# A change to a kernel

A Trainium2 kernel in raw Bass. Each change is traced through the code before it is run; then its result is given, and at the end why.

## The inputs

The reference program's inputs, by name, type and shape:

~~~text
x: float32 [4, 256, 256]
ctx_2048: float32 [4, 256, 256]
L0_ffn_gate_w: float32 [64, 256]
L0_ffn_e_bias: float32 [64]
L0_ffn_gate_proj: float32 [64, 176, 256]
L0_ffn_up_proj: float32 [64, 176, 256]
L0_ffn_down_proj: float32 [64, 256, 176]
L0_ffn_shared_gate_w: float32 [352, 256]
L0_ffn_shared_up_w: float32 [352, 256]
L0_ffn_shared_down_w: float32 [256, 352]
~~~

## The kernel

This version passes the check below. Parts that the changes do not touch are left out, as marked.

~~~python
import concourse.bass as bass
from concourse import mybir
from contextlib import ExitStack
def xattn_moe_kernel(
    nc: bass.Bass,
    x: bass.AP,
    ctx_kn: bass.AP,
    gate_kn: bass.AP,
    e_bias: bass.AP,
    w_gu: bass.AP,
    w_down: bass.AP,
    ws_gu: bass.AP,
    ws_down: bass.AP,
    xfw: bass.AP,
    planes: bass.AP,
    out: bass.AP,
):
    fp32, fp32r, bf16, fp16, i32 = mybir.dt.float32, mybir.dt.float32r, mybir.dt.bfloat16, mybir.dt.float16, mybir.dt.int32
    ALU = mybir.AluOpType
    ACT = mybir.ActivationFunctionType
    X = mybir.AxisListType.X
    P = 128
    T, H = x.shape
    BATCH = ctx_kn.shape[0]
    E = gate_kn.shape[1]
    I = w_down.shape[1]
    GU = 2 * I
    C = T // P
    CPB = C // BATCH
    HC = C // 2
    KB = H // P
    TOPK, NGROUP, TOPG = 8, 8, 4
    GSZ = E // NGROUP
    ROW = H + 2 * E
    LN_EPS, FP8_MAX, ACT_EPS, W_EPS, SCALE = 1e-5, 448.0, 1e-4, 1e-6, 2.5
    I0 = I // 2
    IS = ws_down.shape[0]
    SW = [min(P, IS - a) for a in range(0, IS, P)]
    NS = len(SW)
    TH = T // 2
    assert E & (E - 1) == 0
    assert I0 <= P and I % 2 == 0
    MAX_SLOTS = (T * TOPK + E * (P - 1)) // P
    R = 4
    LAST = 4
    CL = C // LAST
    BLOCK = 8
    QUADS = -(-MAX_SLOTS // R)
    AHEAD = R + 2
    COLS = max(R * QUADS + AHEAD, R * (QUADS + 1) + 3)
    HALF = 127.0 / 256.0
    ROUND = 1.5 * 2.0 ** 23
    ctx = ExitStack()
    with ctx:
        def sb(name, shape, dt=fp32):
            return ctx.enter_context(nc.sbuf_tensor(name, shape, dt))
        def sem(name):
            return ctx.enter_context(nc.semaphore(name))
        ident = sb("ident", [P, P])
        ident_bf = sb("ident_bf", [P, P], bf16)
        ones_bf = sb("ones_bf", [P, P], bf16)
        tri_bf = sb("tri_bf", [P, P], bf16)
        trie_bf = sb("trie_bf", [E, 2, E], bf16)
        ones_f = sb("ones_f", [P, P])
        tie = sb("tie", [P, NGROUP, NGROUP])
        iota_row = sb("iota_row", [P, COLS])
        token1 = sb("token1", [P, C])
        pad_row = sb("pad_row", [P, R, ROW])
        token8 = sb("token8", [P, C])
        xc = sb("xc", [P, C * H + BATCH * KB * H])
        x_sb = xc[:, 0:C * H].rearrange("p (c h) -> p c h", c=C)
        c_sb = xc[:, C * H:].rearrange("p (a n) -> p a n", n=H)
        gate_sb = sb("gate_sb", [P, KB, E])
        bias_sb = sb("bias_sb", [P, E])
        sgu_sb = sb("sgu_sb", [P, KB, 2 * IS])
        sd_sb = sb("sd_sb", [P, NS, H])
        stats = sb("stats", [P, C, 6])
        mv = sb("mv", [P, C, 2])
        var_e = sb("var_e", [P, C])
        std = sb("std", [P, C])
        rstd = sb("rstd", [P, C])
        nt = sb("nt", [P, C])
        early = sb("early", [P, 3 * C * H])
        ln = early[:, 0:C * H].rearrange("p (c h) -> p c h", c=C)
# ... lines 85 to 104 left out
        HALF_C = BATCH * KB * H // 2
# ... lines 106 to 123 left out
        cw, dest = cwd[:, :, 0, :], cwd[:, :, 1, :]
# ... lines 125 to 132 left out
        base = sb("base", [P, E])
# ... lines 134 to 136 left out
        posj = sb("posj", [P, C, 8])
# ... lines 138 to 140 left out
        iota_k = sb("iota_k", [P, COLS, TOPK], fp16)
        oh_p = xc[:, 0:C * P * TOPK // 2].bitcast(fp16).rearrange("p (c q k) -> p c q k", c=C, k=TOPK)
        oh_s = early[:, 0:C * 8 * COLS // 2].bitcast(fp16).rearrange("p (c j k) -> p c j k", c=C, k=TOPK)
        oh_j_f = sb("oh_j_f", [P, C * COLS * TOPK // 2])
        oh_j = oh_j_f[:, :].bitcast(fp16).rearrange("p (c j k) -> p c j k", c=C, k=TOPK)
        slot_ge = sb("slot_ge", [E, COLS])
        used_ge = sb("used_ge", [E, E + 1])
        padv = sb("padv", [P, COLS])
        pad_at = sb("pad_at", [P, -(-COLS // R), R])
        idx_tab = sb("idx_tab", [P, COLS], i32)
        slot_tab = sb("slot_tab", [1, 2], i32)
        nth_tab = sb("nth_tab", [1, COLS], i32)
        quad_tab = sb("quad_tab", [1, QUADS + 1, 2, R], i32)
        used_tab = sb("used_tab", [1, E + 1], i32)
        first_tab = sb("first_tab", [1, E + 1], i32)
        sizes = sb("sizes", [1, 2], i32)
        quads_f = sb("quads_f", [1, 2])
        last_used = sb("last_used", [1, 1])
        s_silu = early[:, 3 * C * H - 2 * TH:3 * C * H].rearrange("p (b t) -> p b t", b=2)
        s_up = early_q[:, :].rearrange("p (b t) -> p b t", b=2)
        s_int = sb("s_int", [P, 2 * NS, TH])
        s_out = sb("s_out", [P, 2, H])
        fin = x1
        gu_ring = early_c[:, 0:R * KB * GU].rearrange("p (r n) -> p r n", r=R)
        d_ring = sb("d_ring", [I0, R, 2, H])
        rows = sb("rows", [P, R, ROW])
        wcol = sb("wcol", [P, 2 * R])
        gidx = sb("gidx", [P, R], i32)
        sidx = sb("sidx", [P, 2 * R], i32)
        r_hi = sb("r_hi", [P, 2, KB, P], fp32r)
        r_lo = sb("r_lo", [P, 2, KB, P], fp32r)
        gu_hi = sb("gu_hi", [P, 2, KB * GU], fp32r)
        gu_lo = sb("gu_lo", [P, 2, KB * GU], fp32r)
        silu = early_t[:, 0:2 * I].rearrange("p (b i) -> p b i", b=2)
        inter = early_t[:, 2 * I:4 * I].rearrange("p (b i) -> p b i", b=2)
        iT = early_c[0:I0, R * KB * GU:R * KB * GU + 4 * P].rearrange("p (b s t) -> p b s t", b=2, s=2)
        y = early_cq[:, :].rearrange("p (r h) -> p r h", r=R)
        RANKS = TOPK * H
        s_int_f = s_int[:, :, :].rearrange("p u t -> p (u t)")
        homes = [(early, 3), (xc, 2), (oh_j_f, 2), (s_int_f, 1)]
        back = [home[:, n * RANKS:(n + 1) * RANKS].rearrange("p (k h) -> p k h", k=TOPK) for home, count in homes for n in range(count)]
        bank = [ctx.enter_context(nc.psum_tensor(f"bank{b}", [P, 512], fp32)) for b in range(8)]
        XT, GB, IT, OB = bank[0:2], bank[2:4], bank[4:6], bank[6:8]
        ld_x = [sem(f"ld_x{h}") for h in range(2)]
        ld_c, ld_gate, ld_bias, ld_sh = (sem(n) for n in ("ld_c", "ld_gate", "ld_bias", "ld_sh"))
        cqs_ok, dqq_ok, qs_ok, qv_ok, cq2_ok = (sem(n) for n in ("cqs_ok", "dqq_ok", "qs_ok", "qv_ok", "cq2_ok"))
        made = sem("made")
        dve = sem("dve")
        ln_var, ln_std = sem("ln_var"), sem("ln_std")
        camax_ok, camaxT_ok, cmx_v, cmx_ok, cbc_ok = (sem(n) for n in ("camax_ok", "camaxT_ok", "cmx_v", "cmx_ok", "cbc_ok"))
        cv_ok, cm_ok, cq_ok, t_ok, tx_ok = (sem(n) for n in ("cv_ok", "cm_ok", "cq_ok", "t_ok", "tx_ok"))
        xq_ok, xqT_ps, xqT_ok, att_ps, att_used = (sem(n) for n in ("xq_ok", "xqT_ps", "xqT_ok", "att_ps", "att_used"))
        xf_ok, xfT_ps, xfT_ok, logit_ps, score_ok = (sem(n) for n in ("xf_ok", "xfT_ps", "xfT_ok", "logit_ps", "score_ok"))
        mask_ok, cnt_ps, ntl_ok, cum_ps = (sem(n) for n in ("mask_ok", "cnt_ps", "ntl_ok", "cum_ps"))
        ohs_ok, ohj_ok, ohp_ok = (sem(n) for n in ("ohs_ok", "ohj_ok", "ohp_ok"))
        tab_ps, ge_ok, slot_ps, regs_ok, tabs_ok = (sem(n) for n in ("tab_ps", "ge_ok", "slot_ps", "regs_ok", "tabs_ok"))
        rows_st, cw_ok, zero_ok = sem("rows_st"), sem("cw_ok"), sem("zero_ok")
        sh_fin_v = sem("sh_fin_v")
        sh_gu, sh_act, sh_up, sh_int, sh_out, sh_outc, sh_fin = (
            sem(n) for n in ("sh_gu", "sh_act", "sh_up", "sh_int", "sh_out", "sh_outc", "sh_fin"))
        row_in = [sem(f"row_in{r}") for r in range(R)]
        gu_in = [sem(f"gu_in{r}") for r in range(R)]
        d_in = [sem(f"d_in{r}") for r in range(R)]
        y_st = [sem(f"y_st{r}") for r in range(R)]
        maskT_ps, maskT_ok, rank_ps, rank_free = (sem(n) for n in ("maskT_ps", "maskT_ok", "rank_ps", "rank_free"))
        pool_go = sem("pool_go")
        gu_there, down_there = sem("gu_there"), sem("down_there")
        wcol_ok = sem("wcol_ok")
        gidx_ok = sem("gidx_ok")
        rhi_ok, ghi_ok, glo_ok = sem("rhi_ok"), sem("ghi_ok"), sem("glo_ok")
        rT_ps, rT_ok, gu_ps, silu_ok, inter_ok, iT_ps, iT_ok, out_ps, y_ok = (
            sem(n) for n in ("rT_ps", "rT_ok", "gu_ps", "silu_ok", "inter_ok", "iT_ps", "iT_ok", "out_ps", "y_ok"))
        back_in = [sem(f"back_in{c}") for c in range(C)]
        y_sum, done = sem("y_sum"), sem("done")
        block = ctx.enter_context(nc.Block())
        def chunks(dram, cols=None):
            return dram[0:T, 0:(cols or dram.shape[1])].rearrange("(c p) h -> p c h", p=P)
        ATT_BUFFER = [0, 1, 2, 0, 1, 0, 1, 0]
        ATT_BANKS = [(4, 6), (5, 7), (0, 1)]
        ATT_AFTER = {c: max(d for d in range(c) if ATT_BUFFER[d] == ATT_BUFFER[c])
                     for c in range(C) if ATT_BUFFER[c] in ATT_BUFFER[:c]}
        MADE = 19
        def loop_over_quads(eng, quads, quad):
            with eng.Fori(0, QUADS, BLOCK) as first:
                with eng.If(first < quads):
                    with eng.Fori(first, first + BLOCK, 2) as pair:
                        for n in range(2):
                            i = (pair + n).with_bounds(min_val=0, max_val=QUADS - 1)
                            with eng.If(i < quads):
                                quad(i, n)
        def load_gu(eng, e, r):
            eng.dma_start(gu_ring[:, r, :], w_gu[bass.ds(e, 1), :, :].rearrange("a p n -> (a p) n")).then_inc(gu_in[r], 16)
        def load_down(eng, e, r):
            eng.dma_start(d_ring[:, r, :, :], w_down[bass.ds(e, 1), :, :].rearrange("a (s p) h -> p (a s) h", p=I0)).then_inc(d_in[r], 16)
        def quads_of(eng):
            return eng.value_load(sizes[0:1, 0:1], min_val=1, max_val=QUADS)
        SLOT_ROWS = [(0, COLS), (COLS, COLS), (2 * COLS, E + 1), (2 * COLS + E + 1, E + 1)]
        SHARED = ["u0", "u1", "u2", "d0", "u3", "d1", "u4", "d2", "u5", "d3", "d4", "d5", "d6", "d7"]
        ONE_HOTS_AT = {"u3": [0], "d1": [1, 2], "u4": [3, 4], "d2": [5, 6], "u5": [7]}
        def gather(pool, r):
            pool.wait_ge(rows_st, 48)
            pool.sem_inc(pool_go, 1)
            pool.indirect_dma_start(
                out=rows[:, r, :], out_offset=None, in_=xfw,
                in_offset=bass.IndirectOffsetOnAxis(ap=gidx[:, r:r + 1], axis=0),
                bounds_check=T + R * P - 1, oob_is_err=True).then_inc(row_in[r], 16)
        def add_chunk(pool, c):
            pool.wait_ge(sh_outc, c + 1)
            pool.tensor_tensor(fin[:, c, :], s_out[:, c % 2, :], x1[:, c, :], ALU.add).then_inc(sh_fin, 1)
        def vector_out(v, c):
            v.wait_ge(sh_out, c + 1)
            v.tensor_tensor(fin[:, c, :], OB[c % 2][:, 0:H], x1[:, c, :], ALU.add).then_inc(sh_fin_v, 1)
        def shared_out(act, c):
            act.wait_ge(sh_out, c + 1)
            if c >= 2:
                act.wait_ge(sh_fin, c - 1)
            act.activation(s_out[:, c % 2, :], OB[c % 2][:, 0:H], ACT.Copy).then_inc(sh_outc, 1)
        def rows_high(act, b):
            act.activation(r_hi[:, b, :, :], XT[b][:, 0:H].rearrange("p (k t) -> p k t", k=KB), ACT.Copy).then_inc(rhi_ok, 1)
        def number(eng, register):
            return eng.snap(register, min_val=0, max_val=E - 1)
        def four_registers(eng, name):
            return [eng.alloc_register(f"{name}{r}") for r in range(R)]
        def load_quad(eng, registers, quad, numbers_only=False):
            part = quad_tab[0:1, bass.ds(quad, 1), (1 if numbers_only else 0):2, :]
            eng.load(registers, part.rearrange("p q a r -> p (q a r)"))
        def weights_high(act, nth, b):
            act.activation(gu_hi[:, b:b + 1, :], gu_ring[:, bass.ds(nth % R, 1), :], ACT.Copy).then_inc(ghi_ok, 1)
        def weights_low(v, nth, b, count):
            v.wait_ge(ghi_ok, count)
            v.tensor_tensor(gu_lo[:, b:b + 1, :], gu_ring[:, bass.ds(nth % R, 1), :], gu_hi[:, b:b + 1, :].bitcast(fp32),
                            ALU.subtract).then_inc(glo_ok, 1)
        def rows_low(v, b, count):
            v.wait_ge(rhi_ok, count)
            v.tensor_tensor(r_lo[:, b, :, :], XT[b][:, 0:H].rearrange("p (k t) -> p k t", k=KB), r_hi[:, b, :, :].bitcast(fp32),
                            ALU.subtract).then_inc(rT_ok, 1)
        def copy_weight(v, e, r, place):
            v.tensor_copy(sidx[:, place:place + 1], rows[:, r, bass.ds(e + (H + E), 1)])
            v.tensor_copy(wcol[:, place:place + 1], rows[:, r, bass.ds(e + H, 1)]).then_inc(wcol_ok, 1)
        def combine(v, r, count):
            v.wait_ge(silu_ok, count)
            b = r % 2
            v.tensor_tensor(inter[:, b, :], silu[:, b, :], GB[b][:, I:GU], ALU.mult).then_inc(inter_ok, 1)
        def shared_gate(act, u):
            act.wait_ge(sh_gu, u + 1)
            if u >= 2:
                act.wait_ge(sh_int, u - 1)
            w = SW[u % NS]
            act.activation(s_silu[0:w, u % 2, :], bank[2 + 2 * (u % 2)][0:w, :], ACT.Silu).then_inc(sh_act, 1)
            act.activation(s_up[0:w, u % 2, :], bank[3 + 2 * (u % 2)][0:w, :], ACT.Copy).then_inc(sh_up, 1)
        @block.sync
        def _(sp):
# ... lines 293 to 304 left out
            sp.wait_ge(xf_ok, C)
            sp.dma_start(chunks(xfw, H), xf[:, :, :]).then_inc(rows_st, 16)
            sp.wait_ge(cw_ok, 2)
            sp.dma_start(xfw[0:T, H:ROW].rearrange("(c p) h -> p c h", p=P), cwd[:, :, :, :].rearrange("p c a e -> p c (a e)")).then_inc(rows_st, 16)
            sp.wait_ge(regs_ok, 1)
            def used_expert(n):
                return sp.value_load(used_tab[0:1, bass.ds(n, 1)], min_val=0, max_val=E - 1)
            def first_slot(n):
                return sp.value_load(first_tab[0:1, bass.ds(n, 1)], min_val=1, max_val=MAX_SLOTS)
            def announce(loaded, place, loads, there):
                sp.wait_ge(loaded[place], loads * 16)
                sp.sem_inc(there, 1)
# ... lines 317 to 332 left out
            e, first = used_expert(R), first_slot(1)
            rings = sp.value_load(sizes[0:1, 1:2], min_val=0, max_val=E // R - 1)
            quads = quads_of(sp)
            sp.wait_ge(glo_ok, first)
            load_gu(sp, e, 0)
            with sp.Fori(0, E // R - 1) as i:
                with sp.If(i < rings):
                    e, first = used_expert(i * R + R), first_slot(i * R + 1)
                    for r in range(R):
                        e_next, first_next = used_expert(i * R + (R + r + 1)), first_slot(i * R + (r + 2))
                        sp.wait_ge(glo_ok, first_next)
                        load_gu(sp, e_next, (r + 1) % R)
                        announce(gu_in, r, i + 2, gu_there)
                        sp.wait_ge(out_ps, first)
                        load_down(sp, e, r)
                        announce(d_in, (r - 1) % R, i + (1 if r == 0 else 2), down_there)
                        e, first = e_next, first_next
            announce(gu_in, 0, rings + 2, gu_there)
            announce(d_in, R - 1, rings + 1, down_there)
            for r in range(R):
                sp.wait_ge(y_st[r], quads * 16 + 16)
            for c in range(C):
                sp.dma_start(back[c], planes[c * TOPK * P:(c + 1) * TOPK * P, :].rearrange("(p k) h -> p k h", k=TOPK)).then_inc(back_in[c], 16)
            for c in range(C):
                sp.wait_ge(y_sum, c + 1)
                sp.dma_start(out[c * P:(c + 1) * P, :], fin[:, c, :]).then_inc(done, 16)
            sp.wait_ge(done, 16 * C)
        @block.gpsimd
        def _(pool):
            steps = [0]
            def step(ins):
                steps[0] += 1
                ins.then_inc(made, 1)
            def cut(t, pattern, mult, op, fill):
                pool.affine_select(out=t, in_=t, compare_op=op, fill=fill, base=0, pattern=pattern,
                                   channel_multiplier=mult).then_inc(made, 1)
                steps[0] += 1
            step(pool.memset(ident[:, :], 0.0))
            step(pool.memset(ident_bf[:, :], 0.0))
            step(pool.memset(tri_bf[:, :], 1.0))
            step(pool.memset(trie_bf[:, :, :], 1.0))
            step(pool.memset(tie[:, :, :], 1.0))
            step(pool.memset(ones_bf[:, :], 1.0))
            step(pool.memset(ones_f[:, :], 1.0))
            step(pool.memset(pad_row[:, :, :], 0.0))
            pool.wait_ge(made, steps[0])
            cut(ident[:, :], [[-1, P]], 1, ALU.not_equal, 1.0)
            cut(ident_bf[:, :], [[-1, P]], 1, ALU.not_equal, 1.0)
            cut(tri_bf[:, :], [[1, P]], -1, ALU.is_gt, 0.0)
            cut(trie_bf[:, :, :], [[-1, 2], [1, E]], -1, ALU.is_ge, 0.0)
            cut(tie[:, :, :], [[1, NGROUP], [-1, NGROUP]], 0, ALU.is_gt, 0.0)
            step(pool.iota(iota_row[:, :], pattern=[[1, COLS]], base=0, channel_multiplier=0,
                           allow_small_or_imprecise_dtypes=True))
            step(pool.iota(iota_k[:, :, :], pattern=[[1, COLS], [0, TOPK]], base=0, channel_multiplier=0,
                           allow_small_or_imprecise_dtypes=True))
            step(pool.iota(pad_at[:, :, :], pattern=[[0, -(-COLS // R)], [P, R]], base=T + 1, channel_multiplier=1,
                           allow_small_or_imprecise_dtypes=True))
            step(pool.iota(token1[:, :], pattern=[[P, C]], base=1, channel_multiplier=1,
                           allow_small_or_imprecise_dtypes=True))
            step(pool.iota(token8[:, :], pattern=[[P * TOPK, C]], base=0, channel_multiplier=TOPK,
                           allow_small_or_imprecise_dtypes=True))
            step(pool.iota(pad_row[:, :, H + E:ROW], pattern=[[P, R], [0, E]], base=T * TOPK, channel_multiplier=1,
                           allow_small_or_imprecise_dtypes=True))
            assert steps[0] == MADE
            pool.wait_ge(made, MADE)
            for r in range(R):
                pool.dma_start(planes[TOPK * T + r * P:TOPK * T + (r + 1) * P, :], pad_row[:, r, 0:H]).then_inc(y_st[r], 16)
            pool.wait_ge(cv_ok, C * KB)
            pool.wait_ge(cm_ok, 1)
            pool.tensor_tensor(cv[:, 0:HALF_C], cv[:, 0:HALF_C], cm[:, 0:HALF_C], ALU.add).then_inc(cq_ok, 1)
            pool.wait_ge(cq_ok, 1)
            pool.tensor_tensor(cq_flat[:, 0:HALF_C], cv[:, 0:HALF_C], cm[:, 0:HALF_C], ALU.subtract).then_inc(cq_ok, 1)
            for c in range(C):
                pool.wait_ge(t_ok, KB * (c + 1))
                pool.tensor_tensor(att[:, ATT_BUFFER[c], :], att[:, ATT_BUFFER[c], :], x_sb[:, c, :], ALU.add).then_inc(tx_ok, 1)
            for what in SHARED[:-HC]:
                n = int(what[1])
                if what[0] == "u":
                    pool.wait_ge(sh_act, n + 1)
                    pool.wait_ge(sh_up, n + 1)
                    w = SW[n % NS]
                    pool.tensor_tensor(s_int[0:w, n, :], s_silu[0:w, n % 2, :], s_up[0:w, n % 2, :], ALU.mult).then_inc(sh_int, 1)
                else:
                    add_chunk(pool, n)
# ... lines 417 to 423 left out
            def quad(i, odd):
                for r in range(R):
                    pool.wait_ge(wcol_ok, i * R + (r + 3))
                    pool.wait_ge(gidx_ok, i * R + (r + AHEAD + 1))
                    gather(pool, (r + 2) % R)
                    pool.wait_ge(y_ok, i * R + (r + 1))
                    pool.sem_inc(pool_go, 1)
                    place = odd * R + r
                    pool.indirect_dma_start(
                        out=planes, out_offset=bass.IndirectOffsetOnAxis(ap=sidx[:, place:place + 1], axis=0),
                        in_=y[:, r, :], in_offset=None, bounds_check=TOPK * T + R * P - 1, oob_is_err=True).then_inc(y_st[r], 16)
            loop_over_quads(pool, quads, quad)
            for r in range(R):
                pool.wait_ge(row_in[r], quads * 16 + (32 if r < 2 else 16))
        @block.scalar
        def _(act):
# ... lines 440 to 452 left out
            def second_root(h):
                act.wait_ge(ln_var, 2 + h)
                act.activation(std[:, h * HC:(h + 1) * HC], var_e[:, h * HC:(h + 1) * HC], ACT.Sqrt).then_inc(ln_std, 1)
# ... lines 456 to 510 left out
            def quad(i, odd):
                for r in range(R):
                    act.wait_ge(iT_ps, i * R + (r + 1))
                    act.activation(iT[:, r % 2, :, :], IT[r % 2][0:I0, 0:2 * P].rearrange("p (s t) -> p s t", s=2),
                                   ACT.Copy).then_inc(iT_ok, 1)
                    act.wait_ge(rT_ps, i * R + (r + 3))
                    rows_high(act, r % 2)
                    nth = number(act, nths[r])
                    if r == R - 1:
                        load_quad(act, nths, i + 1, numbers_only=True)
                    act.wait_ge(gu_there, (nth & (E - 1)) + 1)
                    act.wait_ge(gu_ps, i * R + (r + 2))
                    act.activation(silu[:, (r + 1) % 2, :], GB[(r + 1) % 2][:, 0:I], ACT.Silu).then_inc(silu_ok, 1)
                    weights_high(act, nth, (r + 1) % 2)
                    act.wait_ge(y_st[r], i * 16 + 16)
                    act.wait_ge(out_ps, i * R + (r + 1))
                    place = odd * R + r
                    act.activation(y[:, r, :], OB[r % 2][:, 0:H], ACT.Copy, scale=wcol[:, place:place + 1]).then_inc(y_ok, 1)
            loop_over_quads(act, quads, quad)
        @block.vector
        def _(v):
            made_by = [0]
            def step(ins):
                made_by[0] += 1
                ins.then_inc(dve, 1)
            def settle():
                v.wait_ge(dve, made_by[0])
            def norm_stats(src, c0, c1):
                for c in range(c0, c1):
                    step(v.bn_stats(stats[:, c, :], src[:, c, :]))
                settle()
                for c in range(c0, c1):
                    step(v.bn_aggr(mv[:, c, :], stats[:, c, :]))
                settle()
                v.tensor_scalar(var_e[:, c0:c1], mv[:, c0:c1, 1], LN_EPS, None, ALU.add).then_inc(ln_var, 1)
            def norm_rstd(c0, c1, n):
                cs = slice(c0, c1)
                v.wait_ge(ln_var, n)
                v.wait_ge(ln_std, n)
                step(v.reciprocal(rstd[:, cs], std[:, cs]))
                settle()
                step(v.tensor_tensor(nt[:, cs], rstd[:, cs], rstd[:, cs], ALU.mult))
                settle()
                step(v.scalar_tensor_tensor(nt[:, cs], nt[:, cs], -0.5, var_e[:, cs], ALU.mult, ALU.mult))
                settle()
                step(v.scalar_tensor_tensor(rstd[:, cs], nt[:, cs], 1.5, rstd[:, cs], ALU.add, ALU.mult))
                settle()
            def normalise(dst, src, c):
                return v.tensor_scalar(dst[:, c, :], src[:, c, :], mv[:, c, 0:1], rstd[:, c:c + 1],
                                       ALU.subtract, ALU.mult)
            def magnitude(to, of):
                step(v.tensor_scalar(to.bitcast(i32), of.bitcast(i32), 0x7F800000, None, ALU.bitwise_and))
                settle()
                return v.tensor_scalar(to, to, 2.0 ** -6, 1.5 * 2.0 ** 20, ALU.max, ALU.mult)
            def scales(src, floor, mul, div, to):
                step(v.tensor_scalar(div[:, :], src, floor, None, ALU.max))
                settle()
                step(v.reciprocal(mul[:, :], div[:, :]))
                settle()
                v.tensor_scalar(mul[:, :], mul[:, :], FP8_MAX, None, ALU.mult).then_inc(to, 1)
                v.tensor_scalar(div[:, :], div[:, :], 1.0 / FP8_MAX, None, ALU.mult).then_inc(to, 1)
            for h in range(2):
                v.wait_ge(ld_x[h], 16)
# ... lines 574 to 581 left out
            v.tensor_reduce(camax[:, :], c_sb[:, :, :].rearrange("p a (n m) -> p (a n) m", m=P), X, ALU.max,
                            apply_absolute_value=True).then_inc(camax_ok, 1)
            norm_rstd(0, C, 1)
            for c in range(HC):
                step(normalise(ln, x_sb, c))
            v.wait_ge(camaxT_ok, 1)
            v.tensor_reduce(cmx[:, :], bank[0][0:16, 0:P], X, ALU.max).then_inc(cmx_v, 1)
            v.wait_ge(cmx_v, 1)
            v.tensor_scalar(cdiag[:, :], ident[0:16, 0:16], cmx[:, 0:1], None, ALU.mult).then_inc(cmx_ok, 1)
            for c in range(HC, C):
                step(normalise(ln, x_sb, c))
# ... lines 593 to 600 left out
            for h in range(CPB):
                v.tensor_tensor(
                    dqq[:, h::CPB, :, :], dq[:, :].rearrange("p (c k) -> p c k", k=KB)[:, h::CPB, :].unsqueeze(3)
                    .to_broadcast([P, BATCH, KB, KB]), cdq[:, :].rearrange("p (b k n) -> p b k n", b=BATCH, k=KB),
                    ALU.mult).then_inc(dqq_ok, 1)
            step(v.tensor_tensor(qv[:, 0:HC * H].rearrange("p (s n) -> p s n", n=P), ln_seg[:, 0:C, :],
                                 qs[:, 0:C].unsqueeze(2).to_broadcast([P, C, P]), ALU.mult))
            settle()
            for h in range(2):
# ... lines 610 to 619 left out
                v.tensor_tensor(xq[:, h * HC:(h + 1) * HC, :].rearrange("p c n -> p (c n)"), qv[:, es], qm[:, es],
                                ALU.subtract).then_inc(xq_ok, 1)
            v.wait_ge(cm_ok, 1)
            step(v.tensor_tensor(cv[:, HALF_C:], cv[:, HALF_C:], cm[:, HALF_C:], ALU.add))
            settle()
            v.tensor_tensor(cq_flat[:, HALF_C:], cv[:, HALF_C:], cm[:, HALF_C:], ALU.subtract).then_inc(cq2_ok, 1)
            v.wait_ge(dqq_ok, CPB)
            def attend(c):
                v.wait_ge(att_ps, 2 * c + 2)
                v.wait_ge(tx_ok, c + 1)
                for n in range(KB):
                    cols = slice(n * P, (n + 1) * P)
                    ins = v.scalar_tensor_tensor(x1[:, c, cols], bank[ATT_BANKS[ATT_BUFFER[c]][1]][:, cols], dqq[:, c, 1, n:n + 1],
                                                 att[:, ATT_BUFFER[c], cols], ALU.mult, ALU.add)
                    if n == KB - 1:
                        ins.then_inc(att_used, 1)
                    else:
                        step(ins)
# ... lines 638 to 655 left out
            for h in range(2):
# ... lines 657 to 688 left out
                settle()
                v.tensor_tensor(mask_bf[:, cs, :], replaced[:, cs, :], masked[:, cs, :], ALU.not_equal).then_inc(mask_ok, 1)
            v.wait_ge(mask_ok, 2)
            step(v.tensor_tensor(cw, scores[:, :, :], mask_bf[:, :, :], ALU.mult))
# ... lines 693 to 710 left out
            settle()
            v.tensor_tensor(cw, cw, winv[:, :].unsqueeze(2).to_broadcast([P, C, E]), ALU.mult).then_inc(cw_ok, 1)
            v.wait_ge(cum_ps, 1)
            step(v.tensor_scalar(base[:, :], bank[1][:, E:2 * E], float(P), 1.0, ALU.mult, ALU.add))
# ... lines 715 to 717 left out
            v.tensor_tensor(pos[:, :, :], bank[0][:, :].rearrange("p (c e) -> p c e", c=C),
                            base[:, :].unsqueeze(1).to_broadcast([P, C, E]), ALU.add).then_inc(rank_free, 1)
            v.tensor_scalar(slot_ge[:, :], iota_row[0:E, :], cum_col[:, 0:1], None, ALU.is_ge).then_inc(ge_ok, 1)
            v.tensor_scalar(used_ge[:, :], iota_row[0:E, 0:E + 1], cum_col[:, 1:2], None, ALU.is_ge).then_inc(ge_ok, 1)
            settle()
            v.wait_ge(rank_free, 1)
            step(v.tensor_tensor(pos[:, :, :], pos[:, :, :], mask_bf[:, :, :], ALU.mult))
            settle()
            for c in range(C):
                step(v.max(pos8[:, c, :], pos[:, c, :]))
            settle()
            step(v.tensor_scalar(posj[:, :, :], pos8[:, :, :], 1.0 / P, -1.0 / P - HALF, ALU.mult, ALU.add))
            settle()
            step(v.tensor_scalar(posj[:, :, :], posj[:, :, :], ROUND, ROUND, ALU.add, ALU.subtract))
            settle()
            step(v.tensor_copy(posj_h[:, :, :], posj[:, :, :]))
            step(v.tensor_scalar(posp[:, :, :], posj[:, :, :], -float(P), -1.0, ALU.mult, ALU.add))
            settle()
            step(v.tensor_tensor(posp_h[:, :, :], posp[:, :, :], pos8[:, :, :], ALU.add))
            settle()
            def register_tables():
                v.wait_ge(slot_ps, 1)
                expert_ps, nth_ps, used_ps, first_ps = (bank[1][0:1, a:a + n] for a, n in SLOT_ROWS)
                step(v.tensor_scalar(last_used[:, :], nth_ps[:, COLS - 1:COLS], -1.0, None, ALU.add))
                step(v.tensor_scalar(quads_f[:, 1:2], nth_ps[:, COLS - 1:COLS], 1.0 / R, (R - 1.0) / R - 0.375 - 1.0, ALU.mult, ALU.add))
                quad_of = lambda row, lead: row[:, lead:lead + R * (QUADS + 1)].rearrange("p (q r) -> p q r", r=R)
                step(v.tensor_scalar(slot_tab[:, :], expert_ps[:, 0:2], E - 1.0, None, ALU.min))
                step(v.tensor_scalar(quad_tab[:, :, 0, :], quad_of(expert_ps, 2), E - 1.0, None, ALU.min))
                step(v.tensor_scalar(used_tab[:, :], used_ps, E - 1.0, None, ALU.min))
                step(v.tensor_copy(first_tab[:, :], first_ps))
                settle()
                step(v.tensor_scalar(quad_tab[:, :, 1, :], quad_of(nth_ps, 3), last_used[:, 0:1], None, ALU.min))
                step(v.tensor_scalar(nth_tab[:, :], nth_ps, last_used[:, 0:1], None, ALU.min))
                settle()
                v.tensor_scalar(sizes[:, :], quads_f[:, :], ROUND, ROUND, ALU.add, ALU.subtract).then_inc(regs_ok, 1)
                v.wait_ge(regs_ok, 1)
            for c in range(C):
                if c == HC:
                    v.wait_ge(rank_ps, 1)
                    v.tensor_tensor(dest, bank[0][:, :].rearrange("p (c e) -> p c e", c=C),
                                    token8[:, :].unsqueeze(2).to_broadcast([P, C, E]), ALU.add).then_inc(cw_ok, 1)
                    register_tables()
                v.tensor_tensor(oh_s[:, c, :, :], posj_h[:, c, :].unsqueeze(1).to_broadcast([P, COLS, TOPK]),
                                iota_k[:, :, :], ALU.is_equal).then_inc(ohs_ok, 1)
                v.tensor_tensor(oh_p[:, c, :, :], posp_h[:, c, :].unsqueeze(1).to_broadcast([P, P, TOPK]),
                                iota_k[:, 0:P, :], ALU.is_equal).then_inc(ohp_ok, 1)
            quads = quads_of(v)
            experts, nths = four_registers(v, "v_expert"), four_registers(v, "v_nth")
            first_experts, first_nths = four_registers(v, "v_first_expert")[:2], four_registers(v, "v_first_nth")
            load_quad(v, experts + nths, 0)
            v.load(first_experts, slot_tab[0:1, :])
            v.load(first_nths, nth_tab[0:1, 0:R])
            v.wait_ge(tab_ps, 1)
            step(v.scalar_tensor_tensor(padv[:, :], bank[0][:, 0:COLS], 0.0,
                                        pad_at[:, :, :].rearrange("p q r -> p (q r)")[:, 0:COLS], ALU.is_equal, ALU.mult))
            settle()
            v.scalar_tensor_tensor(idx_tab[:, :], bank[0][:, 0:COLS], -1.0, padv[:, :], ALU.add, ALU.add).then_inc(tabs_ok, 1)
            v.wait_ge(tabs_ok, 1)
            for r in range(R):
                v.tensor_copy(gidx[:, r:r + 1], idx_tab[:, r:r + 1]).then_inc(gidx_ok, 1)
            for c in range(HC, C):
                vector_out(v, c)
                if c < HC + 2:
                    weights_low(v, number(v, first_nths[c - HC]), c - HC, c - HC + 1)
            for f in range(2):
                v.wait_ge(rT_ps, f + 1)
                rows_low(v, f, f + 1)
                copy_weight(v, number(v, first_experts[f]), f, f)
                v.tensor_copy(gidx[:, f:f + 1], idx_tab[:, R + f:R + f + 1]).then_inc(gidx_ok, 1)
            combine(v, 0, 1)
            weights_low(v, number(v, first_nths[2]), 0, 3)
            def quad(i, odd):
                for r in range(R):
                    g = (r + 2) % R
                    v.wait_ge(rT_ps, i * R + (r + 3))
                    rows_low(v, r % 2, i * R + (r + 3))
                    copy_weight(v, number(v, experts[r]), g, (odd * R + r + 2) % (2 * R))
                    combine(v, (r + 1) % R, i * R + (r + 2))
                    v.tensor_copy(gidx[:, g:g + 1], idx_tab[:, bass.ds(i * R + (r + AHEAD), 1)]).then_inc(gidx_ok, 1)
                    nth = number(v, nths[r])
                    if r == R - 1:
                        load_quad(v, experts + nths, i + 1)
                    weights_low(v, nth, (r + 1) % 2, i * R + (r + 4))
            loop_over_quads(v, quads, quad)
            v.wait_ge(sh_fin, HC)
            v.wait_ge(sh_fin_v, HC)
            for c in range(C):
                v.wait_ge(back_in[c], 16)
                step(v.tensor_tensor(back[c][:, 0:4, :], back[c][:, 0:4, :], back[c][:, 4:8, :], ALU.add))
                settle()
                step(v.tensor_tensor(back[c][:, 0:2, :], back[c][:, 0:2, :], back[c][:, 2:4, :], ALU.add))
                settle()
                step(v.tensor_tensor(back[c][:, 0, :], back[c][:, 0, :], back[c][:, 1, :], ALU.add))
                settle()
                v.tensor_tensor(fin[:, c, :], fin[:, c, :], back[c][:, 0, :], ALU.add).then_inc(y_sum, 1)
        @block.tensor
        def _(pe):
            pe.wait_ge(made, MADE)
            pe.wait_ge(camax_ok, 1)
            pe.transpose(bank[0][0:16, 0:P], camax[:, :], ident[:, :]).then_inc(camaxT_ok, 1)
            pe.wait_ge(cmx_ok, 1)
            pe.matmul(bank[1][:, 0:16], ones_f[0:16, :], cdiag[:, :], start=True, stop=True).then_inc(cbc_ok, 1)
            for h in range(2):
                pe.wait_ge(xq_ok, h + 1)
                to = bank[2 + h][:, :].bitcast(bf16).rearrange("p (c k t) -> p c k t", c=HC, k=KB)
                for c in range(HC):
                    for k in range(KB):
                        ins = pe.transpose(to[:, c, k, :], xq[:, h * HC + c, k * P:(k + 1) * P], ident_bf[:, :])
                ins.then_inc(xqT_ps, 1)
            for c in range(C):
# ... lines 828 to 834 left out
                for k in range(KB):
                    pe.matmul(bank[ATT_BANKS[ATT_BUFFER[c]][k]][:, 0:H], xqT[:, c, k, :],
                              cq[:, (c // CPB) * KB + k, :], start=True, stop=True).then_inc(att_ps, 1)
            def turn_normalised(h):
                for c in range(h * HC, (h + 1) * HC):
                    pe.wait_ge(xf_ok, c + 1)
                    for k in range(KB):
                        at = ((c % 2) * KB + k) * P
                        ins = pe.transpose(bank[(c // 2) % 2][:, at:at + P], xf[:, c, k * P:(k + 1) * P], ident[:, :])
                    if c % 2:
                        ins.then_inc(xfT_ps, 1)
            def logits(h):
                pe.wait_ge(ld_gate, 16)
                for c in range(h * HC, (h + 1) * HC):
                    pe.wait_ge(xfT_ok, c // 2 + 1)
                    at = (c - h * HC) * E
                    for k in range(KB):
                        ins = pe.matmul(bank[4 + h][:, at:at + E], xfT[:, k, c * P:(c + 1) * P], gate_sb[:, k, :],
                                        start=(k == 0), stop=(k == KB - 1))
                ins.then_inc(logit_ps, 1)
            def shared_gate_up(u):
                h, s = u // NS, u % NS
                if u >= 2:
                    pe.wait_ge(sh_up, u - 1)
                    pe.wait_ge(sh_act, u - 1)
                elif u == 1:
                    pe.wait_ge(score_ok, 2)
# ... lines 862 to 867 left out
            def shared_down(c):
                h, at = c // HC, (c % HC) * P
                pe.wait_ge(sh_int, NS * (h + 1))
                if c >= HC + 2:
                    pe.wait_ge(sh_fin_v, c - HC - 1)
                elif c >= 2:
                    pe.wait_ge(sh_outc, c - 1)
                for s in range(NS):
                    ins = pe.matmul(OB[c % 2][:, 0:H], s_int[0:SW[s], h * NS + s, at:at + P], sd_sb[0:SW[s], s, :],
                                    start=(s == 0), stop=(s == NS - 1))
                ins.then_inc(sh_out, 1)
            def counts():
                pe.wait_ge(mask_ok, 2)
                for c in range(C):
                    for d in range(c + 1):
                        pe.matmul(bank[0][:, c * E:(c + 1) * E], (tri_bf if d == c else ones_bf)[:, :], mask_bf[:, d, :],
                                  start=(d == 0), stop=(d == c))
                for c in range(C):
                    ins = pe.matmul(bank[1][0:E, 0:1], mask_bf[:, c, :], ones_bf[:, 0:1], start=(c == 0), stop=(c == C - 1))
                ins.then_inc(cnt_ps, 1)
            def cumulate():
                pe.wait_ge(ntl_ok, 2)
                pe.matmul(bank[1][:, 0:2 * E], ntl_bf[:, :], trie_bf[:, :, :].rearrange("p a e -> p (a e)"), start=True, stop=True)
                pe.matmul(bank[1][0:E, 2 * E:2 * E + 2], trie_bf[:, 0, :], nh_bf[:, :], start=True, stop=True).then_inc(cum_ps, 1)
            def slot_experts():
                pe.wait_ge(ge_ok, 2)
                rows_of = ((ones_f[0:E, 0:1], slot_ge), (has[:, 0:1], slot_ge), (ones_f[0:E, 0:1], used_ge), (ntl[:, 0:1], used_ge))
                for (a, n), (weight, beyond) in zip(SLOT_ROWS, rows_of):
                    ins = pe.matmul(bank[1][0:1, a:a + n], weight, beyond[:, :], start=True, stop=True)
                ins.then_inc(slot_ps, 1)
            def ranks():
                for h in range(2):
# ... lines 900 to 903 left out
                    for c in range(HC):
                        ins = pe.matmul(bank[0][0:E, c * P:(c + 1) * P], mask_bf[:, h * HC + c, :], ident_bf[:, :], start=True, stop=True)
                    ins.then_inc(maskT_ps, 1)
                pe.wait_ge(maskT_ok, 2)
                for c in range(C):
                    ins = pe.matmul(bank[0][:, c * E:(c + 1) * E], maskT[:, c * P:(c + 1) * P], trie_bf[:, 1, :], start=True, stop=True)
                ins.then_inc(rank_ps, 1)
            def places():
                pe.wait_ge(cw_ok, 2)
                for n in range(C * 8):
                    c = n // 8
                    if n % 8 == 0:
                        pe.wait_ge(ohj_ok, c + 1)
                        pe.wait_ge(ohp_ok, c + 1)
                    ins = pe.matmul(bank[0][:, 0:COLS], oh_p[:, c, :, n % 8], oh_j[:, c, :, n % 8], start=(n == 0), stop=(n == C * 8 - 1))
                ins.then_inc(tab_ps, 1)
# ... lines 920 to 925 left out
            between = {"u2": [counts], "d0": [cumulate], "u3": [slot_experts, ranks], "d3": [places]}
            for what in SHARED[1:]:
                (shared_gate_up if what[0] == "u" else shared_down)(int(what[1]))
                for routing in between.get(what, []):
                    routing()
            def turn_rows(r, b):
                for k in range(KB):
                    ins = pe.transpose(XT[b][:, k * P:(k + 1) * P], rows[:, r, k * P:(k + 1) * P], ident[:, :])
                ins.then_inc(rT_ps, 1)
            def gate_up(b):
                parts = [(gu, r, k) for k in range(KB) for gu, r in ((gu_hi, r_hi), (gu_lo, r_hi), (gu_hi, r_lo))]
                for s, (gu, r, k) in enumerate(parts):
                    ins = pe.matmul(GB[b][:, 0:GU], r[:, b, k, :], gu[:, b, k * GU:(k + 1) * GU],
                                    start=(s == 0), stop=(s == len(parts) - 1))
                ins.then_inc(gu_ps, 1)
            pe.wait_ge(tabs_ok, 1)
            for f in range(2):
                pe.wait_ge(row_in[f], 16)
                turn_rows(f, f)
            pe.wait_ge(glo_ok, 1)
            pe.wait_ge(rT_ok, 1)
            gate_up(0)
            nths = four_registers(pe, "pe_nth")
            pe.load(nths, nth_tab[0:1, 0:R])
            quads = quads_of(pe)
            def quad(i, odd):
                for r in range(R):
                    b = r % 2
                    pe.wait_ge(row_in[(r + 2) % R], i * 16 + (16 if r + 2 < R else 32))
                    turn_rows((r + 2) % R, b)
                    pe.wait_ge(inter_ok, i * R + (r + 1))
                    for s in range(2):
                        ins = pe.transpose(IT[b][0:I0, s * P:(s + 1) * P], inter[:, b, s * I0:(s + 1) * I0], ident[:, :])
                    ins.then_inc(iT_ps, 1)
                    pe.wait_ge(glo_ok, i * R + (r + 2))
                    pe.wait_ge(rT_ok, i * R + (r + 2))
                    gate_up((r + 1) % 2)
                    nth = number(pe, nths[r])
                    place = bass.ds(nth % R, 1)
                    pe.wait_ge(down_there, (nth & (E - 1)) + 1)
                    if r == R - 1:
                        pe.load(nths, nth_tab[0:1, bass.ds(i * R + R, R)])
                    pe.wait_ge(iT_ok, i * R + (r + 1))
                    for s in range(2):
                        ins = pe.matmul(OB[b][:, 0:H], iT[:, b, s, :], d_ring[:, place, s, :], start=(s == 0), stop=(s == 1))
                    ins.then_inc(out_ps, 1)
            loop_over_quads(pe, quads, quad)
def kernel(x, ctx_2048, L0_ffn_gate_w, L0_ffn_e_bias, L0_ffn_gate_proj, L0_ffn_up_proj, L0_ffn_down_proj,
# ... lines 974 to 977 left out
    def arr(a):
        return np.asarray(a)
    def by_half(w):
        return w.reshape(w.shape[0], w.shape[1] // 128, 128).transpose(2, 1, 0)
    def gate_up(gate, up):
        return by_half(np.concatenate([gate, up])).reshape(128, -1)
    xs = arr(x)
    b, s, h = xs.shape
# ... lines 986 to 1003 left out
    ins = [nc.dram_tensor(k, v.shape, mybir.dt.from_np(v.dtype), kind="ExternalInput").ap() for k, v in host.items()]
    xfw = nc.dram_tensor("xfw", (t + 512, h + 2 * e), fp32).ap()
    planes = nc.dram_tensor("planes", (8 * t + 512, h), fp32).ap()
    out = nc.dram_tensor("out", (t, h), fp32, kind="ExternalOutput").ap()
# ... lines 1008 to 1011 left out
~~~

## The check

Each version is built for the chip and then run in the instruction-level simulator with its race detector on. The run must end, and the outputs must be finite and agree with the reference within bounds. A version can fail by a data race, a semaphore race, a deadlock, NaN or inf, wrong values, a read of memory that it has not written, or a refusal by the build. The simulator fills memory that was never written with NaN and refuses most reads of bytes that still belong to an earlier tile. The race detector takes semaphore waits and drains, with what follows from them, as order. Queue order serves between TensorE's matmuls and transposes, except in the row-tile case below; on another engine it does not order a compute instruction's write after an earlier compute instruction's read, whatever the distance. It also counts as data races, when nothing orders them, two engines on one PSUM bank and 32-partition quadrant, reads included; two matmuls from different row tiles of one tiling mode into one bank and quadrant; and two Pool instructions in which different Q7 cores both read or both write the same 16 partitions, the cores being counted from each operand's start partition. A wait on an engine's compute instruction covers its earlier compute instructions. Most reads of SBUF or PSUM bytes last written under another tensor's name are refused, padding included.

## Change 1, to the kernel above

~~~diff
--- before.py
+++ after.py
@@ -66,7 +66,11 @@
         iota_row = sb("iota_row", [P, COLS])
         token1 = sb("token1", [P, C])
         pad_row = sb("pad_row", [P, R, ROW])
-        token8 = sb("token8", [P, C])
+        token0 = sb("token0", [P, C])
+        slot_top = sb("slot_top", [P, TOPK])
+        slot_max = sb("slot_max", [TOPK, 1])
+        rank_quads = sb("rank_quads", [1, TOPK])
+        rank_tab = sb("rank_tab", [1, TOPK], i32)
         xc = sb("xc", [P, C * H + BATCH * KB * H])
         x_sb = xc[:, 0:C * H].rearrange("p (c h) -> p c h", c=C)
         c_sb = xc[:, C * H:].rearrange("p (a n) -> p a n", n=H)
@@ -175,10 +179,10 @@
         inter = early_t[:, 2 * I:4 * I].rearrange("p (b i) -> p b i", b=2)
         iT = early_c[0:I0, R * KB * GU:R * KB * GU + 4 * P].rearrange("p (b s t) -> p b s t", b=2, s=2)
         y = early_cq[:, :].rearrange("p (r h) -> p r h", r=R)
-        RANKS = TOPK * H
+        PLANE = C * H
         s_int_f = s_int[:, :, :].rearrange("p u t -> p (u t)")
         homes = [(early, 3), (xc, 2), (oh_j_f, 2), (s_int_f, 1)]
-        back = [home[:, n * RANKS:(n + 1) * RANKS].rearrange("p (k h) -> p k h", k=TOPK) for home, count in homes for n in range(count)]
+        back = [home[:, n * PLANE:(n + 1) * PLANE].rearrange("p (c h) -> p c h", c=C) for home, count in homes for n in range(count)]
         bank = [ctx.enter_context(nc.psum_tensor(f"bank{b}", [P, 512], fp32)) for b in range(8)]
         XT, GB, IT, OB = bank[0:2], bank[2:4], bank[4:6], bank[6:8]
         ld_x = [sem(f"ld_x{h}") for h in range(2)]
@@ -210,7 +214,9 @@
         rhi_ok, ghi_ok, glo_ok = sem("rhi_ok"), sem("ghi_ok"), sem("glo_ok")
         rT_ps, rT_ok, gu_ps, silu_ok, inter_ok, iT_ps, iT_ok, out_ps, y_ok = (
             sem(n) for n in ("rT_ps", "rT_ok", "gu_ps", "silu_ok", "inter_ok", "iT_ps", "iT_ok", "out_ps", "y_ok"))
-        back_in = [sem(f"back_in{c}") for c in range(C)]
+        back_in = [sem(f"back_in{k}") for k in range(TOPK - 1)]
+        final_in = [sem(f"final_in{a}") for a in range(LAST)]
+        top_ok, top_ps, max_ok, max_ps, ranks_ok = (sem(n) for n in ("top_ok", "top_ps", "max_ok", "max_ps", "ranks_ok"))
         y_sum, done = sem("y_sum"), sem("done")
         block = ctx.enter_context(nc.Block())
         def chunks(dram, cols=None):
@@ -349,14 +355,22 @@
                         e, first = e_next, first_next
             announce(gu_in, 0, rings + 2, gu_there)
             announce(d_in, R - 1, rings + 1, down_there)
+            def plane(k, c0, c1):
+                return planes[k * T + c0 * P:k * T + c1 * P, :].rearrange("(c p) h -> p c h", p=P)
+            sp.wait_ge(ranks_ok, 1)
+            for k in range(TOPK - 1):
+                stored = sp.value_load(rank_tab[0:1, TOPK - 1 - k:TOPK - k], min_val=32, max_val=16 * QUADS + 16)
+                for r in range(R):
+                    sp.wait_ge(y_st[r], stored)
+                sp.dma_start(back[k], plane(k, 0, C)).then_inc(back_in[k], 16)
             for r in range(R):
                 sp.wait_ge(y_st[r], quads * 16 + 16)
-            for c in range(C):
-                sp.dma_start(back[c], planes[c * TOPK * P:(c + 1) * TOPK * P, :].rearrange("(p k) h -> p k h", k=TOPK)).then_inc(back_in[c], 16)
-            for c in range(C):
-                sp.wait_ge(y_sum, c + 1)
-                sp.dma_start(out[c * P:(c + 1) * P, :], fin[:, c, :]).then_inc(done, 16)
-            sp.wait_ge(done, 16 * C)
+            for a in range(LAST):
+                sp.dma_start(back[TOPK - 1][:, a * CL:(a + 1) * CL, :], plane(TOPK - 1, a * CL, (a + 1) * CL)).then_inc(final_in[a], 16)
+            for a in range(LAST):
+                sp.wait_ge(y_sum, a + 1)
+                sp.dma_start(chunks(out)[:, a * CL:(a + 1) * CL, :], fin[:, a * CL:(a + 1) * CL, :]).then_inc(done, 16)
+            sp.wait_ge(done, 16 * LAST)
         @block.gpsimd
         def _(pool):
             steps = [0]
@@ -389,7 +403,7 @@
                            allow_small_or_imprecise_dtypes=True))
             step(pool.iota(token1[:, :], pattern=[[P, C]], base=1, channel_multiplier=1,
                            allow_small_or_imprecise_dtypes=True))
-            step(pool.iota(token8[:, :], pattern=[[P * TOPK, C]], base=0, channel_multiplier=TOPK,
+            step(pool.iota(token0[:, :], pattern=[[P, C]], base=0, channel_multiplier=1,
                            allow_small_or_imprecise_dtypes=True))
             step(pool.iota(pad_row[:, :, H + E:ROW], pattern=[[P, R], [0, E]], base=T * TOPK, channel_multiplier=1,
                            allow_small_or_imprecise_dtypes=True))
@@ -754,8 +768,9 @@
             for c in range(C):
                 if c == HC:
                     v.wait_ge(rank_ps, 1)
-                    v.tensor_tensor(dest, bank[0][:, :].rearrange("p (c e) -> p c e", c=C),
-                                    token8[:, :].unsqueeze(2).to_broadcast([P, C, E]), ALU.add).then_inc(cw_ok, 1)
+                    v.scalar_tensor_tensor(dest, bank[0][:, :].rearrange("p (c e) -> p c e", c=C), float(T),
+                                           token0[:, :].unsqueeze(2).to_broadcast([P, C, E]), ALU.mult, ALU.add).then_inc(cw_ok, 1)
+                    v.tensor_reduce(slot_top[:, :], posj[:, :, :].rearrange("p c k -> p k c"), X, ALU.max).then_inc(top_ok, 1)
                     register_tables()
                 v.tensor_tensor(oh_s[:, c, :, :], posj_h[:, c, :].unsqueeze(1).to_broadcast([P, COLS, TOPK]),
                                 iota_k[:, :, :], ALU.is_equal).then_inc(ohs_ok, 1)
@@ -784,8 +799,16 @@
                 rows_low(v, f, f + 1)
                 copy_weight(v, number(v, first_experts[f]), f, f)
                 v.tensor_copy(gidx[:, f:f + 1], idx_tab[:, R + f:R + f + 1]).then_inc(gidx_ok, 1)
+            v.wait_ge(top_ps, 1)
+            v.tensor_reduce(slot_max[:, :], bank[4][0:TOPK, H:H + P], X, ALU.max).then_inc(max_ok, 1)
             combine(v, 0, 1)
             weights_low(v, number(v, first_nths[2]), 0, 3)
+            v.wait_ge(max_ps, 1)
+            step(v.tensor_scalar(rank_quads[:, :], bank[4][0:1, H + P:H + P + TOPK], 1.0 / R, -0.375, ALU.mult, ALU.add))
+            settle()
+            step(v.tensor_scalar(rank_quads[:, :], rank_quads[:, :], ROUND, ROUND, ALU.add, ALU.subtract))
+            settle()
+            v.tensor_scalar(rank_tab[:, :], rank_quads[:, :], 16.0, 32.0, ALU.mult, ALU.add).then_inc(ranks_ok, 1)
             def quad(i, odd):
                 for r in range(R):
                     g = (r + 2) % R
@@ -801,15 +824,14 @@
             loop_over_quads(v, quads, quad)
             v.wait_ge(sh_fin, HC)
             v.wait_ge(sh_fin_v, HC)
-            for c in range(C):
-                v.wait_ge(back_in[c], 16)
-                step(v.tensor_tensor(back[c][:, 0:4, :], back[c][:, 0:4, :], back[c][:, 4:8, :], ALU.add))
-                settle()
-                step(v.tensor_tensor(back[c][:, 0:2, :], back[c][:, 0:2, :], back[c][:, 2:4, :], ALU.add))
-                settle()
-                step(v.tensor_tensor(back[c][:, 0, :], back[c][:, 0, :], back[c][:, 1, :], ALU.add))
-                settle()
-                v.tensor_tensor(fin[:, c, :], fin[:, c, :], back[c][:, 0, :], ALU.add).then_inc(y_sum, 1)
+            for k in range(TOPK - 1):
+                v.wait_ge(back_in[k], 16)
+                step(v.tensor_tensor(fin[:, :, :], fin[:, :, :], back[k], ALU.add))
+                settle()
+            for a in range(LAST):
+                cs = slice(a * CL, (a + 1) * CL)
+                v.wait_ge(final_in[a], 16)
+                v.tensor_tensor(fin[:, cs, :], fin[:, cs, :], back[TOPK - 1][:, cs, :], ALU.add).then_inc(y_sum, 1)
         @block.tensor
         def _(pe):
             pe.wait_ge(made, MADE)
@@ -938,6 +960,10 @@
                     ins = pe.matmul(GB[b][:, 0:GU], r[:, b, k, :], gu[:, b, k * GU:(k + 1) * GU],
                                     start=(s == 0), stop=(s == len(parts) - 1))
                 ins.then_inc(gu_ps, 1)
+            pe.wait_ge(top_ok, 1)
+            pe.wait_ge(sh_act, 2 * NS)
+            pe.wait_ge(sh_up, 2 * NS)
+            pe.transpose(bank[4][0:TOPK, H:H + P], slot_top[:, :], ident[:, :]).then_inc(top_ps, 1)
             pe.wait_ge(tabs_ok, 1)
             for f in range(2):
                 pe.wait_ge(row_in[f], 16)
@@ -945,6 +971,8 @@
             pe.wait_ge(glo_ok, 1)
             pe.wait_ge(rT_ok, 1)
             gate_up(0)
+            pe.wait_ge(max_ok, 1)
+            pe.matmul(bank[4][0:1, H + P:H + P + TOPK], slot_max[:, :], ident[0:TOPK, 0:TOPK], start=True, stop=True).then_inc(max_ps, 1)
             nths = four_registers(pe, "pe_nth")
             pe.load(nths, nth_tab[0:1, 0:R])
             quads = quads_of(pe)
~~~

### Trace

1. The hunks, in order.
   - Declarations: `token8` becomes `token0`; new `slot_top`, `slot_max`, `rank_quads`, `rank_tab`.
   - `back`: each home piece is viewed as `[P, C, H]` (plane size `PLANE = C * H`), not `[P, TOPK, H]`.
   - Semaphores: 7 `back_in`, 4 `final_in`, and `top_ok, top_ps, max_ok, max_ps, ranks_ok`.
   - sync: plane k is loaded after `y_st[r] >= stored` for its own rank; the last plane and the output go in four parts.
   - gpsimd: the iota of `token0`.
   - vector: `dest = rank * T + token`; a reduce into `slot_top`; a reduce and a scale that read `bank[4]`; `rank_tab`; a new final sum.
   - tensor: a transpose into `bank[4][0:8, H:H+P]` and a matmul into `bank[4][0:1, H+P:H+P+8]`.

2. Sizes. `ATT_BUFFER` has 8 entries, so C = 8 and T = 1024. `bank[0][:, :]` viewed as `(c e)` is 512 wide, so E = 64. KB = 2 attention banks give H = 256. MAX_SLOTS = (8192 + 8128) // 128 = 127, QUADS = 32, COLS = max(134, 135) = 135. PLANE = 2048 equals the old RANKS, so `back` covers the same bytes as before. The columns used in `bank[4]` are 256 to 383 and 384 to 391, inside 512.

3. Is the destination right? `trie_bf[:, 1, :]` keeps 1 where e - p - 1 >= 0, so the rank counts selected experts with a lower number. `dest = rank * 1024 + token` covers rows 0 to 8191 once each. Padding goes to T * TOPK + r * P + p, from 8192 up, inside `bounds_check=TOPK * T + R * P - 1`. The load `planes[k * T + c0 * P : ...]` as `(c p) h` matches the token order. The fp32 values are exact. One operand is in PSUM and one in SBUF, which is legal for VectorE.

4. Does `stored` name the right count? `pos8` comes from `v.max`; indices run from the largest position to the smallest, and experts occupy ascending slots, so rank k sits at index 7 - k. `rank_tab[0:1, TOPK - 1 - k:TOPK - k]` takes that index. For slots 0, 1, 2, 3, s/4 - 0.375 is -0.375, -0.125, 0.125, 0.375, all rounding to 0; slot 4 gives 0.625, rounding to 1. The result 16q + 32 counts the 16 of the pad store plus q + 1 scatters. Slot 126 gives q = 31 and 528, equal to `max_val=16 * QUADS + 16`. `act.wait_ge(y_st[r], i * 16 + 16)` stands before each new `y[:, r, :]`, so one scatter per `y_st[r]` is in flight and 16q + 32 means it has landed. The count holds.

5. Can an early load of `back[k]` overwrite something live? `back[0..2]` lie in `early`, `back[3..4]` in `xc`, `back[5..6]` in `oh_j_f`, `back[7]` in `s_int_f`. The last readers shown are Pool on `s_silu`, PE in `places` on `oh_p` and `oh_j`, and PE in `shared_down` on `s_int`. PE waits `sh_int` up to 6 and `ohj_ok`, `ohp_ok` before its expert loop. SP waits on y_st of at least 32, which follows `y_ok`, `out_ps` and so those PE instructions. The sync queue has also sent all weight loads by then. The lines that define `early_c`, `early_q`, `early_cq` and `early_t` are left out; no finding rests on them.

6. Do loads of `planes` meet later scatters? Plane k's rows are all stored once its highest slot's quad is stored; later scatters name rows of higher planes or padding. By addresses there is no overlap.

7. Does the added handshake lock? Vector gives `top_ok` at c == HC; PE waits for it after its shared work, then gives `top_ps` before `tabs_ok`. Vector waits `top_ps` after `rows_low` for f = 0 and 1 and after two `weights_low`. PE reaches its `max_ok` wait after `gate_up(0)`, which needs `glo_ok` 1 and `rT_ok` 1, both already given. Vector's `max_ps` wait needs `max_ok`, given earlier on the same queue. SP waits `ranks_ok` after its last `announce`, so no weight load hangs on it. No cycle appears in these lines.

8. `bank[4]` before the expert loop. The shared gate units with odd u use banks 4 and 5. `pe.wait_ge(sh_act, 2 * NS)` and the same on `sh_up` stand before the new transpose, so ACT's reads are over. Vector's max reduce follows `top_ps`; the PE matmul into columns 384 to 391 follows `max_ok`. These three are ordered. The transpose reads 128 partitions of `slot_top`, all written; the matmul reads `slot_max` `[8, 1]` and `ident[0:8, 0:8]`, both starting at partition 0.

9. `bank[4]` after the matmul. The next access on vector is
   `step(v.tensor_scalar(rank_quads[:, :], bank[4][0:1, H + P:H + P + TOPK], ...))`, behind `v.wait_ge(max_ps, 1)`.
   `IT` is `bank[4:6]`, so PE's loop writes the same bank at i = 0, r = 0:
   `pe.transpose(IT[b][0:I0, s * P:(s + 1) * P], inter[:, b, ...])` with b = 0, columns 0 to 255, partitions from 0.
   Does anything place the read before that write?

10. PE's waits between the `max_ps` matmul and that transpose are two.
    - `row_in[2] >= 16`. In Pool's loop the first `gather(pool, 2)` waits `wcol_ok` 3 and `gidx_ok` 7, but Pool's final wait, `quads * 16 + (32 if r < 2 else 16)`, shows one gather per ring place 2 and 3 before the loop. So 16 comes from the prologue, whose four `gidx` columns vector wrote long before. The gather lines are left out, but the loop's own gather would make 32.
    - `inter_ok >= 1`. This is given by `combine(v, 0, 1)`, which vector issues before `weights_low(v, number(v, first_nths[2]), 0, 3)` and before the `rank_quads` read. A wait on it covers vector instructions up to `combine`, not the later read.
    The wait `glo_ok` i * R + r + 2 = 2 comes after the transposes, and is met by the second `weights_low`, also before the read. `turn_rows(2, 0)` writes XT[0] and waits on nothing else.

11. The reverse order also fails: vector's read waits on `max_ps` only, which precedes the loop transpose on PE. So the read on VectorE and the write on TensorE are unordered in both directions, on bank 4 and partitions 0 to 31. Disjoint columns do not separate them: the Trainium skill's PSUM page says that TensorE and VectorE on one bank and quadrant at once raise `PSUM_COLLISION`, whichever addresses they touch. Vector may also still be held in `weights_low` for `ghi_ok` 3 while PE writes. ACT's read of `IT[0]` after `iT_ps` 1 is likewise unordered against the vector read.

12. The rest. The final sum waits each `back_in[k]`, settles between adds, and gives `y_sum` 1 to 4 for LAST = 4 parts; `done` ends at 64. `rank_tab` is written before `ranks_ok`. These close.

13. Weighing. The arithmetic, counts and buffer reuse hold. The one fault is the `rank_quads` read of `bank[4]` against the first `IT[0]` transpose, with no wait between them on any schedule. The forecast is a data race by PSUM bank conflict.

Verdict before the run: it fails with a data race (chance of passing: 6 in 100).

### Result

The version failed with a data race.

~~~text
PsumBankConflict: PSUM bank conflict (core 0): PE WRITE(bank4) and the earlier DVE READ(bank4) both use PSUM bank 4, partitions 0-31, and nothing orders them: the earlier instruction is DVE instruction #289 and engine PE is only synchronized with DVE instructions through #287.
Prior Instruction I-1846 : DVE TensorScalarPtr wait:S[max_ps]>=1 out=[dt.float32@rank_quads_set:[[8, 1], [1, 8]]] in=[dt.float32@bank4_set+384:[[512, 1], [1, 8]], 0.25, -0.375] op0=AluOpType.mult reverse0=False op1=AluOpType.add reverse1=False apply_transpose=False is_tensor_scalar_addr=False is_scalar_tensor_tensor=False is_tensor_tensor_scan=False negate_second_output=False  update:S[dve]++1
Current Instruction I-2664 :  PE Matmult wait:S[inter_ok]>=R[PE_tmp_2661] out=[dt.float32@bank4_set:[[512, 88], [1, 128]]] in=[dt.float32@ident_set:[[128, 128], [1, 128]], dt.float32@early_t_set+352:[[1024, 128], [1, 88]]] start_tensor_calc=True stop_tensor_calc=True is_transpose=True tile_size=(128, 128) tile_position=(0, 0) 
~~~

## Trying a fix

Steps 9 to 11 found this fault: PE I-2664 is the loop's first `IT[0]` transpose, and DVE #289 (I-1846) is the `rank_quads` read of bank 4. PE's `inter_ok` wait reaches only #287, the `combine`. PE needs a wait on something after #289; `ranks_ok` supplies it.

~~~diff
--- before.py
+++ after.py
@@ -977,4 +977,5 @@
             pe.load(nths, nth_tab[0:1, 0:R])
             quads = quads_of(pe)
+            pe.wait_ge(ranks_ok, 1)
             def quad(i, odd):
                 for r in range(R):
~~~

`ranks_ok` comes after the `rank_quads` read on the vector queue, so PE's loop writes bank 4 later, and ACT's `IT[0]` read follows through `iT_ps`. The risk is a deadlock: vector must first pass `ghi_ok` 3 and `max_ps` 1. PE gives the latter before the new wait; the former likely comes from ACT's left-out prologue, since the loop's first is the fourth. A hidden race around the early plane loads is the other risk. Chance of passing: 87 in 100.

The patched version passed the check.

The run confirms the cure and the guess that the left-out prologue of ACT gives `ghi_ok` 3; the patched version was not run on a chip. It adds more order than needed: `turn_rows(2, 0)` now waits for `weights_low` and `rank_tab` too. By the check's rules, the same wait before the `iT_ps` transposes, or the read issued with its `max_ps` wait before `combine(v, 0, 1)`, would also serve.

## Why change 1 failed

By the check's rule, a wait on an engine's compute instruction covers its earlier compute instructions, not its later ones, and two engines on one bank and quadrant need order in whichever columns they work. `max_ps` orders the matmul before the read, not the read before a later write. The kernel before the change had no vector read of `bank[4]` at this point. By the Trainium skill's PSUM page, if the two overlap on a chip, the hardware raises an error and the read can return wrong data.

The trace in hindsight. The trace reached the real cause. Step 10 decided it: "A wait on it covers vector instructions up to `combine`, not the later read". Step 9 named both accesses and their columns.

The recounts hold: 127 slots, 32 quads, 135 columns, a top count of 528, and `done` at 64.

Step 10 inferred the left-out prologue gathers from Pool's final wait. The pass supports it: PE waits for `row_in[2]` before it gives `rT_ps` 3, vector needs that before `wcol_ok` 3, and the loop's own gather waits for that count, so without a prologue gather the run would have locked. Step 5 judged only the printed readers of the homes; the pass supports it in the simulator.

Step 11 also named ACT's read of `IT[0]` against the vector read. The message does not report that pair; the patched version orders it through `ranks_ok` and then `iT_ps`.

To carry over. When a change adds a read of a PSUM bank that a later loop reuses, find the waits on the first writer's engine up to that write, and check that one of them reaches the read: it must need an increment by the read, by a later compute instruction on the reader's engine or from behind a later drain there, directly or through another wait. Disjoint columns in one quadrant do not help.
